# A change to a kernel

A Trainium2 kernel in raw Bass. Each change is traced through the code before it is run; then its result is given, and at the end why.

## The inputs

From the reference program:

~~~python
kernel_name = 'mk_adaln_ffn_d1_seqx_r4_cf9f3c'
_drawn_inputs = setup_inputs
def setup_inputs(seed: int=0):
    np.random.seed(seed)
    _w = jnp.asarray
    def _rec_inputs():
        import jax
        import jax.numpy as jnp
        _rk = jax.random.key(seed)
        x = -0.000125 + 0.9999 * jax.random.normal(jax.random.fold_in(_rk, 1), (128, 64, 256), jnp.float32)
        _lenS = 64 - jax.random.randint(jax.random.fold_in(_rk, 7), (128,), 0, max(1, 64 // 4) + 1, jnp.int32)
        _lenS2 = 64 - jax.random.randint(jax.random.fold_in(_rk, 8), (128,), 0, max(1, 64 // 4) + 1, jnp.int32)
        cond_1024 = 0.00513981 + 1.0024 * jax.random.normal(jax.random.fold_in(_rk, 11), (128, 256), jnp.float32)
        return (x, cond_1024)
    x, cond_1024 = _rec_inputs()
    def _L0_cond_setup():
        import jax, jax.numpy as jnp
        import numpy as np
        IN_FEATURES = 256
        OUT_FEATURES = 256
        BATCH = 32
        SEQ = 256
        EPS = 1e-08
        key = jax.random.key(seed)
        k1, k2, k3 = jax.random.split(key, 3)
        Efou = jax.random.normal(k1, (BATCH, SEQ, IN_FEATURES), dtype=jnp.float32)
        y = jax.random.normal(k2, (BATCH, IN_FEATURES), dtype=jnp.float32)
        weight = jax.random.normal(k3, (IN_FEATURES, OUT_FEATURES), dtype=jnp.float32)
        return {'Efou': Efou, 'y': y, 'weight': weight}
    _L0_cond_all = _L0_cond_setup()
    _L0_cond_in = {k: v for k, v in _L0_cond_all.items() if k in ('weight',)}
    del _L0_cond_all
    def _L0_ffn_setup():
        import jax, jax.numpy as jnp
        import numpy as np
        TOP_K = 2
        CAP_FACTOR = 1.25
        def _gelu(x):
            return 0.5 * x * (1.0 + jnp.tanh(jnp.sqrt(2.0 / jnp.pi) * (x + 0.044715 * x ** 3)))
        key = jax.random.key(seed)
        ks = jax.random.split(key, 6)
        B, S, D, F, E = (4, 512, 256, 1024, 8)
        return {'hidden_states': jax.random.normal(ks[0], (B, S, D), dtype=jnp.float32), 'wr': jax.random.normal(ks[1], (E, D), dtype=jnp.float32) * 0.02, 'w1': jax.random.normal(ks[2], (E, D, F), dtype=jnp.float32) * 0.02, 'b1': jnp.zeros((E, F), dtype=jnp.float32), 'w2': jax.random.normal(ks[3], (E, F, D), dtype=jnp.float32) * 0.02, 'b2': jnp.zeros((E, D), dtype=jnp.float32)}
    _L0_ffn_all = _L0_ffn_setup()
    _L0_ffn_in = {k: v for k, v in _L0_ffn_all.items() if k in ('wr', 'w1', 'b1', 'w2', 'b2')}
    del _L0_ffn_all
    return {'x': x, 'cond_1024': cond_1024, 'L0_cond_weight': _L0_cond_in['weight'], 'L0_ffn_wr': _L0_ffn_in['wr'], 'L0_ffn_w1': _L0_ffn_in['w1'], 'L0_ffn_b1': _L0_ffn_in['b1'], 'L0_ffn_w2': _L0_ffn_in['w2'], 'L0_ffn_b2': _L0_ffn_in['b2']}
def setup_inputs(seed=0):
    import zlib
    import numpy as np
    out = dict(_drawn_inputs(seed))
    spreads = {'L0_ffn_b1': (0.0, 0.305), 'L0_ffn_b2': (0.0, 0.1)}
    factors = {}
    for name, (base, spread) in spreads.items():
        noise = np.random.default_rng([zlib.crc32(name.encode()), seed]).standard_normal(out[name].shape)
        drawn = base * np.exp(spread * noise) if base else spread * noise
        out[name] = jnp.asarray(drawn.astype(out[name].dtype))
    for name, factor in factors.items():
        out[name] = (out[name] * factor).astype(out[name].dtype)
    return out
~~~

## The kernel

This version passes the check below. Parts that the changes do not touch are left out, as marked.

~~~python
from contextlib import ExitStack
import numpy as np
import concourse.bass as bass
from concourse import mybir
F32 = mybir.dt.float32
F32R = mybir.dt.float32r
BF16 = mybir.dt.bfloat16
F16 = mybir.dt.float16
I32 = mybir.dt.int32
ALU = mybir.AluOpType
ACT = mybir.ActivationFunctionType
AX_X = mybir.AxisListType.X
P = 128
B, S, D = 128, 64, 256
E, F, TOP_K = 8, 1024, 2
T = B * S
CAP = max(8, int(max(1, T * TOP_K // E) * 1.25))
KC = D // P
FC = F // P
# ... lines 20 to 27 left out
X_RING = 4
ROW_RING = 2
HOT_RING = 3
M_RING = 3
# ... lines 32 to 36 left out
SUBS = 3
SLOTS = SUBS * P
# ... lines 39 to 54 left out
RING = 4
# ... lines 56 to 58 left out
WCOLS = KC * F
PIECE = 512
PIECES = 2 * WCOLS // PIECE
# ... lines 62 to 66 left out
def build(nc, x, x_t, cond_t, w, wr_t, w1, b1_t, w2, b2, ident, tri, expert_low, slot_base, middle_ids, lanes, columns,
# ... lines 68 to 74 left out
    with ExitStack() as ctx:
        def sb(name, shape, dt=F32):
            return ctx.enter_context(nc.sbuf_tensor("sb_" + name, shape, dt))
        def sem(name):
            return ctx.enter_context(nc.semaphore(name))
        bank = [ctx.enter_context(nc.psum_tensor(f"bank{i}", [P, 512], F32)) for i in range(8)]
# ... lines 81 to 90 left out
        w_sb = sb("w", [P, KC, D])
        wsq_sb = sb("wsq", [P, KC, D])
        b1_sb = sb("b1", [P, E * FC])
        b2_sb = sb("b2", [P, E * D])
        warm_sb = sb("warm", [P, 1])
        b1_now = [sb(f"b1_now{u}", [P, FC]) for u in range(2)]
        empty_sb = sb("empty", [P, ROW])
        plan_sb = sb("plan_consts", [P, FULL + (E + 1) * E + 2 * E * FULL])
        early_sb = sb("early_consts", [P, 2 * EARLY_TILES])
        slot_sb = sb("slot_consts", [P, 3, TILES_E])
        steps_e = sb("steps_e", [P, E, FULL])
        more_e = sb("more_e", [P, 2, E, FULL])
        count_e = sb("count_e", [P, 2, E])
        blocks_e = sb("blocks_e", [P, 2, E])
        field_e = sb("field_e", [P, E + 1])
        sums_e = sb("sums_e", [P, 2, E + 1, E])
        before_e = sb("before_e", [P, 2, E + 1])
        plan = sb("plan", [P, 4 * (E + 1) + 1], I32)
        plan_f = sb("plan_f", [P, E + 1])
        valid = sb("valid", [P, E, TILES_E])
        upper = sb("upper", [P, E, TILES_E])
        lower_list = sb("lower_list", [P, COLS])
        ids = sb("ids", [P, EARLY_TILES + COLS], I32)
        short = sb("short", [P, EARLY_TILES])
        spare = sb("spare", [P, EARLY_TILES])
        early_ids = sb("early_ids", [P, EARLY_TILES])
        missing = sb("missing", [P, 1])
        spare_row = sb("spare_row", [P, 1], I32)
        ys_t = sb("ys_t", [P, KC, B])
        ysq_t = sb("ysq_t", [P, KC, B])
        var_t = sb("var_t", [P, KC, B])
        root_t = sb("root_t", [P, KC, B])
        tmp_t = sb("tmp_t", [P, KC, B])
        d_t = sb("d_t", [P, KC, B])
        x_in = [sb(f"x{i}", [P, KC, ROWS]) for i in range(X_RING)]
        hid_t = [sb(f"hid_t{i}", [P, KC, ROWS]) for i in range(2)]
        rows = [sb(f"rows{i}", [P, TS, ROW]) for i in range(ROW_RING)]
        RE = [P, TS, E]
        rest = sb("rest", RE)
        hit = sb("hit", RE)
        chosen = sb("chosen", [P, 2, TS, E])
        first, second = chosen[:, 0, :, :], chosen[:, 1, :, :]
        mask = sb("mask", RE, BF16)
        of_set = sb("of_set", [P, E], BF16)
        before = sb("before", [P, E], BF16)
        slot_e = sb("slot_e", RE)
        over = sb("over", RE)
        top = sb("top", [P, 2, TS])
        low = sb("low", [P, 2, TS])
        gap = sb("gap", [P, TS])
        ratio = sb("ratio", [P, TS])
        gate = sb("gate", [P, 2, TS])
        picked = sb("picked", [P, 2, TS, E])
        slot_of = sb("slot_of", [P, 2, TS])
        near = sb("near", [P, 2, TS])
# ... lines 146 to 153 stand in the diff
        add_ids = sb("add_ids", [P, SUBS], I32)
        ids_ring = sb("ids_ring", [P, 4 * SUBS], I32)
        XT = KC * SLOTS
        xt_hi = sb("xt_hi", [P, XT], F32R)
        xt_lo = sb("xt_lo", [P, XT], F32R)
        h_raw_sb = sb("h_raw", [P, RING * SLOTS])
        h_raw = [h_raw_sb[:, i * SLOTS:(i + 1) * SLOTS] for i in range(RING)]
        h_hi = [sb(f"h_hi{i}", [P, SLOTS], F32R) for i in range(RING)]
        h_lo = [sb(f"h_lo{i}", [P, SLOTS], F32R) for i in range(RING)]
        y = [sb(f"y{s}", [P, D]) for s in range(SUBS)]
        def hot_area(tile, i, n):
            size = TOP_K * n * TILES
            flat = tile[:, :].bitcast(F16)[:, i * size:(i + 1) * size]
            return flat
        def lane_area(flat):
            return flat.rearrange("p (c n j) -> p c n j", c=TOP_K, j=TILES)
        def col_area(flat):
            return flat.rearrange("p (v n b) -> p v n b", b=2, n=COLS)
        lane_ring = [lane_area(hot_area(h_raw_sb, i, P)) for i in range(HOT_RING)]
        col_ring = [col_area(hot_area(b2_sb, i, COLS)) for i in range(HOT_RING)]
        LAST_SET = GROUPS - JOINED
        def lane_hot(g):
            if g < LAST_SET:
                return lane_ring[g % HOT_RING]
            flat = hid_t[(g - LAST_SET) // 2][:, :, :].rearrange("p k n -> p (k n)").bitcast(F16)
            at = (g - LAST_SET) % 2 * (TOP_K * P * TILES)
            return lane_area(flat[:, at:at + TOP_K * P * TILES])
        def col_hot(g):
            if g < LAST_SET:
                return col_ring[g % HOT_RING]
            flat = x_in[g - LAST_SET][:, :, :].rearrange("p k n -> p (k n)").bitcast(F16)
            return col_area(flat[:, 0:TOP_K * COLS * TILES])
        cond_in = sem("cond_in")
        w_in = sem("w_in")
        const_in = sem("const_in")
        late_in = sem("late_in")
        b2_in = sem("b2_in")
        set_dve = sem("set_dve")
        pad_zero = sem("pad_zero")
        set_pe = sem("set_pe")
        set_act = sem("set_act")
        var_ready = sem("var_ready")
        d_step = sem("d_step")
        d_ready = sem("d_ready")
        zeros = sem("zeros")
        ones_set = sem("ones_set")
        xs_first = sem("xs_first")
        w_loaded = sem("w_loaded")
        x_loaded = [sem(f"x_loaded{i}") for i in range(X_RING)]
        xs_lower = sem("xs_lower")
        xs_upper = sem("xs_upper")
        m_done = sem("m_done")
        hid_lower = sem("hid_lower")
        hid_upper = sem("hid_upper")
        back_done = sem("back_done")
        row_copied = sem("row_copied")
        step = sem("step")
        gap_ready = sem("gap_ready")
        ratio_ready = sem("ratio_ready")
        mask_ready = sem("mask_ready")
        counted = sem("counted")
        pos_done = sem("pos_done")
        rows_ready = sem("rows_ready")
        lanes_found = sem("lanes_found")
        lanes_numbered = sem("lanes_numbered")
        half_counted = sem("half_counted")
        half_saved = sem("half_saved")
        third_saved = sem("third_saved")
        early_step = sem("early_step")
        early_ready = sem("early_ready")
        base_step = sem("base_step")
        rows_stored = [sem(f"rows_stored{i}") for i in range(ROW_RING)]
        slots_ready = sem("slots_ready")
        lanes_ready = sem("lanes_ready")
        cols_ready = sem("cols_ready")
        listed = sem("listed")
        ids_ready = sem("ids_ready")
        totals_read = sem("totals_read")
        plan_step = sem("plan_step")
        plan_ready = sem("plan_ready")
        out_written = sem("out_written")
        pool_paced = sem("pool_paced")
        sp_paced = sem("sp_paced")
        bias_now = sem("bias_now")
        gather_listed = sem("gather_listed")
        add_listed = sem("add_listed")
        gathered = sem("gathered")
        gathered_third = sem("gathered_third")
        t_done = sem("t_done")
        meta_done = sem("meta_done")
        w_hi_done = sem("w_hi_done")
        w_lo_done = sem("w_lo_done")
        xt_hi_done = sem("xt_hi_done")
        xt_ready = sem("xt_ready")
        h_open = sem("h_open")
# ... lines 249 to 254 stand in the diff
        added_last = sem("added_last")
        D_PARTS = (slice(0, FIRST_BATCHES), slice(FIRST_BATCHES, B))
        var_bank = bank[7][:, 0:KC * B].rearrange("p (k b) -> p k b", k=KC)
        CONSTS = 9
        LATE = 4
        SPLIT_AT = (2, 3, 4, 5)
        assert PIECES == 2 * len(SPLIT_AT)
        m_bank = [bank[0], bank[1], bank[2]]
        hid_of = [hid_lower, hid_upper]
        list_bank = bank[3]
        list_part = [list_bank[:, i * COLS:(i + 1) * COLS] for i in range(3)]
        back_bank = [bank[4], bank[5], bank[6]]
        pos_bank = bank[7]
        COUNT_AT = TS * E
        HALF_AT = COUNT_AT + E
        THIRD_AT = HALF_AT + E
# ... lines 271 to 276 stand in the diff
            all_three = eng.value_load(plan[0:1, bass.ds(e, 1)], min_val=0)
            before = all_three // 256
            return before, before + all_three % 16 + LONG_LEAST, before + all_three // 16 % 16 + LEAST
        def long_plan_of(eng, e):
            all_three = eng.value_load(plan[0:1, bass.ds(e, 1)], min_val=0)
            longs = eng.value_load(plan[0:1, bass.ds(e + 2 * (E + 1), 1)], min_val=LONG_LEAST)
            shorts = eng.value_load(plan[0:1, bass.ds(e + 3 * (E + 1), 1)], min_val=0)
            return longs, shorts, all_three % 16 + LONG_LEAST, all_three // 256 + all_three // 16 % 16 + LEAST
        def all_blocks(eng, less=0):
            at = less * (E + 1) + E
            return eng.value_load(plan[0:1, at:at + 1], min_val=256 * (E * LEAST - less * LAG)) // 256
        block = ctx.enter_context(nc.Block())
        @block.sync
        def _(sp):
            def load_x(g):
                sp.dma_start(x_in[g % X_RING][:, :, :], x_cols[g, :, :, :]).then_inc(x_loaded[g % X_RING], 16)
            def copy_x(g):
                sp.dma_start(out_copy[g, :, :], x_copy[g, :, :]).then_inc(out_written, 16)
            def load_weights(e):
                sp.dma_start(w_raw[:, 0:WCOLS].rearrange("p (k f) -> p k f", k=KC),
                             w1_rows[e, :, :, :]).then_inc(w_loaded, 16)
                sp.dma_start(w_raw[:, WCOLS:2 * WCOLS].rearrange("p (c d) -> p c d", c=FC),
                             w2_rows[e, :, :, :]).then_inc(w_loaded, 16)
            sp.dma_start(w_sb[:, :, :].rearrange("p k o -> p (k o)"), w).then_inc(w_in, 16)
            for g in range(X_RING):
                load_x(g)
            sp.wait_ge(zeros, 1)
            sp.wait_ge(set_dve, 1)
            for s in range(PAD // P):
                sp.dma_start(hidden[s * P:(s + 1) * P, :], empty_sb[:, :]).then_inc(pad_zero, 16)
                sp.dma_start(out[s * P:(s + 1) * P, :], empty_sb[:, 0:D]).then_inc(out_written, 16)
            load_weights(0)
            def store_rows(s):
                sp.wait_ge(rows_ready, s + 1)
                sp.dma_start(hidden[PAD + s * TS * P:PAD + (s + 1) * TS * P, :].rearrange("(j p) c -> p j c", p=P),
                             rows[s % ROW_RING][:, :, :]).then_inc(rows_stored[s % ROW_RING], 16)
            for g in range(X_RING, GROUPS):
                sp.wait_ge(m_done, KC * (g - X_RING + 1))
                load_x(g)
                if g == X_RING + 2:
                    for tile, src in ((plan_sb[:, :], plan_consts), (b1_sb[:, :], b1_t), (early_sb[:, :], early_consts),
                                      (slot_sb[:, :, :], slot_consts.rearrange("p (v t) -> p v t", v=3))):
                        sp.dma_start(tile, src).then_inc(late_in, 16)
                copy_x(g - X_RING)
                if g % JOINED == 2 and g >= 2 * JOINED:
                    store_rows(g // JOINED - 2)
            sp.wait_ge(t_done, 1)
            store_rows(SETS - 2)
            sp.wait_ge(listed, LAST_SET)
            sp.dma_start(b2_sb[:, :], b2.rearrange("e d -> (e d)").partition_broadcast(P)).then_inc(b2_in, 16)
            store_rows(SETS - 1)
            for g in range(GROUPS - X_RING, GROUPS):
                copy_x(g)
            sp.wait_ge(t_done, 2)
            sp.wait_ge(w_lo_done, PIECES)
# ... lines 332 to 338 left out
            sp.sem_inc(sp_paced)
            sp.wait_ge(added_last, 16 * SHORT)
        @block.gpsimd
        def _(pool):
            def list_block(k, tile, subs=SUBS):
                block_ids = ids[:, bass.ds(tile, subs)]
                pool.tensor_copy(gather_ids[:, 0:subs], block_ids)
                if subs < SUBS:
                    pool.tensor_copy(ids_ring[:, bass.ds((k % 4) * SUBS + subs, 1)], spare_row[:, :])
                pool.tensor_copy(ids_ring[:, bass.ds((k % 4) * SUBS, subs)], block_ids).then_inc(gather_listed, 1)
            def gather(sets=SETS, subs=SUBS):
                for s in range(subs):
                    pool.indirect_dma_start(
                        xg[:, s, :], None, hidden[0:PAD + sets * TS * P, :],
                        bass.IndirectOffsetOnAxis(gather_ids[:, s:s + 1], axis=0),
                    ).then_inc(gathered if s < SHORT else gathered_third, 16)
            def adds(b, subs=SUBS, last=False):
                if not isinstance(b, int) or b > 0:
                    pool.wait_ge(added, b * (16 * SUBS))
                    pool.sem_inc(pool_paced)
                pool.tensor_copy(add_ids[:, :], ids_ring[:, bass.ds((b % 4) * SUBS, SUBS)]).then_inc(add_listed, 1)
                pool.wait_ge(add_listed, b + 1)
                pool.sem_inc(pool_paced)
                if subs < SUBS and not last:
                    pool.indirect_dma_start(
                        out, bass.IndirectOffsetOnAxis(add_ids[0:FEW_ROWS, subs:subs + 1], axis=0),
                        y[subs][0:FEW_ROWS, :], None, compute_op=ALU.add,
                    ).then_inc(added, 16)
                for s in range(subs):
                    pool.wait_ge(y_ready, b * SUBS + (s + 1))
                    pool.sem_inc(pool_paced)
                    pool.indirect_dma_start(
                        out, bass.IndirectOffsetOnAxis(add_ids[:, s:s + 1], axis=0),
                        y[s][:, :], None, compute_op=ALU.add,
                    ).then_inc(added_last if last else added, 16)
            def next_block(k, tile, sets=SETS, subs=SUBS):
                pool.wait_ge(t_done, k)
                pool.sem_inc(pool_paced)
                pool.wait_ge(meta_done, k)
                pool.sem_inc(pool_paced)
                list_block(k, tile, subs)
                pool.wait_ge(gather_listed, k + 1)
                pool.sem_inc(pool_paced)
# ... lines 382 to 417 left out
        def _(pe):
            pe.wait_ge(ones_set, 1)
            for _ in range(WARM):
                pe.matmul(bank[6][:, 0:P], ones_sb[:, :], ones_sb[:, :], start=True, stop=True)
            pe.wait_ge(set_dve, 4)
            for o in range(KC):
                for k in range(KC):
                    last = pe.matmul(bank[7][:, o * B:(o + 1) * B], wsq_sb[:, k, o * P:(o + 1) * P],
                                     ysq_t[:, k, :], start=(k == 0), stop=(k == KC - 1))
            last.then_inc(set_pe, 1)
            def modulate(g):
# ... lines 429 to 433 left out
                for o in range(KC):
# ... lines 435 to 437 left out
                    for k in range(KC):
                        mm = pe.matmul(m_bank[c % M_RING][:, :], w_sb[:, k, o * P:(o + 1) * P],
                                       x_in[g % X_RING][:, k, :], start=(k == 0), stop=(k == KC - 1))
                    mm.then_inc(m_done, 1)
            def turn_back(g):
                pe.wait_ge(hid_lower, g + 1)
                pe.wait_ge(hid_upper, g + 1)
                for j in range(TILES):
# ... lines 446 to 451 left out
                    pe.matmul(tile[:, P:2 * P + E], hid_t[g % 2][:, 1, j * P:(j + 1) * P],
                              back_sb[:, P + E:2 * (P + E)], start=False, stop=True,
                              skip_group_check=True).then_inc(back_done, 1)
# ... lines 455 to 469 left out
                          before[:, :].unsqueeze(1).to_broadcast(RE), start=False, stop=True).then_inc(pos_done, 1)
            def list_slots(g):
                part = max(0, g // JOINED - 1)
                if g == 2 * JOINED:
                    pe.wait_ge(half_saved, 1)
                if g == LAST_SET:
                    pe.wait_ge(third_saved, 1)
                pe.wait_ge(lanes_numbered, g + 1)
                pe.wait_ge(cols_ready, g + 1)
                for c in range(TOP_K):
                    for j in range(TILES):
                        mm = pe.matmul(list_part[part], lane_hot(g)[:, c, :, j],
                                       col_hot(g)[:, c * (TILES // 2) + j // 2, :, j % 2],
                                       start=(g in (0, 2 * JOINED, LAST_SET) and c == 0 and j == 0),
                                       stop=(g + 1 in (2 * JOINED, LAST_SET, GROUPS) and c == TOP_K - 1 and j == TILES - 1))
                mm.then_inc(listed, 1)
            pe.wait_ge(w_in, 16)
            modulate(0)
            for g in range(1, GROUPS):
                modulate(g)
                if g == 1:
                    pe.wait_ge(const_in, 16 * CONSTS)
                first_set = g == JOINED + 1
                if g % JOINED == 1 and g > JOINED and not first_set:
                    positions(g // JOINED - 1)
                turn_back(g - 1)
                if first_set:
                    positions(0)
                if g % JOINED == 3 and g > JOINED:
                    list_slots(g - 7)
                    list_slots(g - 6)
                if g % JOINED == 0 and g > JOINED:
                    list_slots(g - 6)
                    list_slots(g - 5)
                if g == 3 * JOINED:
                    pe.wait_ge(counted, 2)
                    pe.matmul(pos_bank[:, HALF_AT:HALF_AT + E], ones_sb[:, :], before[:, :],
                              start=True, stop=True).then_inc(half_counted, 1)
                if g == GROUPS - 1:
                    pe.wait_ge(counted, 3)
                    pe.matmul(pos_bank[:, THIRD_AT:THIRD_AT + E], ones_sb[:, :], before[:, :],
                              start=True, stop=True)
            def transpose_block(subs=SUBS):
                for k in range(KC):
                    for s in range(subs):
                        mm = pe.transpose(x_bank[k][:, s * P:(s + 1) * P],
                                          xg[:, s, k * UPPER_AT:k * UPPER_AT + P], ident_sb)
                mm.then_inc(t_done, 1)
            def first_product(u, f, subs=SUBS, rows_split=None):
                h = h_bank[f % H_BANKS][:, 0:subs * P]
                for k in range(KC):
                    cols = slice(k * F + f * P, k * F + (f + 1) * P)
                    rows = slice(k * SLOTS, k * SLOTS + subs * P)
                    if rows_split is not None:
                        pe.wait_ge(xt_ready, rows_split + (k + 1))
                    pe.matmul(h, w_hi[u][:, cols], xt_hi[:, rows], start=(k == 0), stop=False)
# ... lines 526 to 531 stand in the diff
                    hi = h_hi[f % RING][:, s * P:(s + 1) * P]
                    lo = h_lo[f % RING][:, s * P:(s + 1) * P]
                    y = y_bank[s] if only is None else last_y_bank[s]
                    pe.matmul(y, hi, w_hi[u][:, cols], start=(f == 0 and (s != 1 or only is not None)), stop=False,
                              skip_group_check=True)
                    pe.matmul(y, hi, w_lo[u][:, cols], start=False, stop=False, skip_group_check=True)
                    mm = pe.matmul(y, lo, w_hi[u][:, cols], start=False, stop=(f == FC - 1), skip_group_check=True)
# ... lines 539 to 557 stand in the diff
                        if subs_next == SUBS:
                            pe.wait_ge(gathered_third, longs * 16 + 16)
                        transpose_block(subs_next)
# ... lines 561 to 583 stand in the diff
                for f in range(3, FC):
                    bank_read(b, f - 2)
                    first_product(u, f, SHORT)
                    if f == 3:
                        pe.wait_ge(y_read, b * SUBS + SUBS)
                    if f - 3 < FC - RING:
                        chunk_split(b, f - 3)
                        for s in range(SHORT):
                            second_product(u, f - 3, SHORT, only=s)
                for s in range(SHORT):
                    for f in range(FC - RING, FC):
                        chunk_split(b, f)
                        second_product(u, f, SHORT, only=s)
            pe.wait_ge(gathered, 16 * SHORT)
            pe.wait_ge(gathered_third, 16)
            pe.wait_ge(hid_lower, GROUPS)
            pe.wait_ge(hid_upper, GROUPS)
            transpose_block()
            turn_back(GROUPS - 1)
            list_slots(LAST_SET - 2)
            list_slots(LAST_SET - 1)
            pe.wait_ge(w_lo_done, PIECES)
            pe.wait_ge(xt_ready, KC)
            pe.wait_ge(row_copied, GROUPS * TILES)
            for f in range(OPEN):
                first_product(0, f)
            def expert(u, e):
                longs, shorts, n_long, end = long_plan_of(pe, e)
                so_far = longs + n_long
                with pe.Fori(longs, so_far - 1) as l:
                    one_block(u, u, l + shorts, l + 1)
                short_at = so_far + shorts
                one_block(u, u, short_at - 1, so_far, subs_next=SHORT)
                with pe.Fori(short_at, end - 1) as b:
                    one_block(u, u, b, so_far, subs=SHORT, subs_next=SHORT)
                if e == E - 1:
                    last_block(u, end - 1)
                else:
                    one_block(u, 1 - u, end - 1, so_far, PIECES * (e + 2), subs=SHORT)
            for b in range(EARLY):
                one_block(0, 0, b, b + 1)
            pe.wait_ge(plan_ready, 1)
            _, _, end = plan_of(pe, 0)
            with pe.Fori(EARLY, end - 1) as b:
                one_block(0, 0, b, b + 1)
            one_block(0, 1, end - 1, end, PIECES * 2)
            for e in range(1, E):
                expert(e % 2, e)
        @block.scalar
        def _(act):
            act.dma_start(ys_t[:, :, :].rearrange("p k b -> p (k b)"), cond_t).then_inc(cond_in, 16)
            act.wait_ge(zeros, 1)
            act.activation(warm_sb[:, :], empty_sb[:, 0:1], ACT.Sqrt)
            for at in (0, P + 2 * E):
                act.dma_start(back_sb[:, at:at + P], ident).then_inc(const_in, 16)
# ... lines 639 to 644 left out
            def scale_x(g):
                act.wait_ge(x_loaded[g % X_RING], 16 * (g // X_RING + 1))
                for i in range(GB):
                    cols = x_in[g % X_RING][:, 0, i * S:(i + 1) * S]
                    b = g * GB + i
                    ins = act.mul(cols, cols, ys_t[:, 0, b:b + 1])
# ... lines 651 to 654 left out
            def split_piece(u, i, n_loaded):
                if i == 0:
                    act.wait_ge(w_loaded, n_loaded)
                cols = slice(i * PIECE, (i + 1) * PIECE)
                act.copy(w_hi[u][:, cols], w_raw[:, cols]).then_inc(w_hi_done, 1)
# ... lines 660 to 671 left out
            def scale_hidden(g):
# ... lines 673 to 676 left out
                for i in range(GB):
                    cols = slice(i * S, (i + 1) * S)
                    b = g * GB + i
                    ins = act.mul(hid_t[g % 2][:, 0, cols], m_bank[KC * g % M_RING][:, cols], d_t[:, 0, b:b + 1])
# ... lines 681 to 702 left out
            def gelu(u, b, f, subs=SUBS):
                act.wait_ge(h_open, b * FC + (f + 1))
                for h in (h_raw[f % RING], h_hi[f % RING]):
# ... lines 706 to 708 left out
            def one_block(u, e, b, piece0, last=False, subs=SUBS):
                for f in range(FC):
                    gelu(u, b, f, subs)
                    if isinstance(b, int) and b == 0 and f == 1:
                        odds(SETS - 1)
                    if f == 6 and not last:
                        act.wait_ge(h_open, b * FC + FC)
# ... lines 716 to 718 left out
            def bias(u, e):
                act.copy(b1_now[u][:, :], b1_sb[:, bass.ds(e * FC, FC)]).then_inc(bias_now, 1)
# ... lines 721 to 748 left out
        def _(dve):
# ... lines 750 to 755 left out
            scale = 1.0 / float(np.sqrt(np.float32(D)))
# ... lines 757 to 764 left out
            def scale_x(g):
                dve.wait_ge(x_loaded[g % X_RING], 16 * (g // X_RING + 1))
                cols = x_in[g % X_RING][:, 1, :].rearrange("p (b s) -> p b s", s=S)
                dve.tensor_tensor(cols, cols, by_batch(ys_t, 1, g), ALU.mult).then_inc(xs_upper, 1)
            def scale_lower(g):
                dve.wait_ge(x_loaded[g % X_RING], 16 * (g // X_RING + 1))
                cols = x_in[g % X_RING][:, 0, :].rearrange("p (b s) -> p b s", s=S)
                dve.tensor_tensor(cols, cols, by_batch(ys_t, 0, g), ALU.mult).then_inc(xs_first, 1)
# ... lines 773 to 811 left out
            def split_piece(u, i, count):
                cols = slice(i * PIECE, (i + 1) * PIECE)
                dve.wait_ge(w_hi_done, count)
                dve.tensor_tensor(w_lo[u][:, cols], w_raw[:, cols], w_hi[u][:, cols].bitcast(F32),
# ... lines 816 to 830 left out
            def choose(s):
# ... lines 832 to 846 left out
                after(mark(dve.tensor_tensor(second, low3, over_e(low[:, 1, :]), ALU.is_equal)))
                dve.tensor_tensor(mask[:, :, :], first, second, ALU.add).then_inc(mask_ready, 1)
            def set_gates(s):
# ... lines 850 to 856 left out
                dve.sem_inc(rows_ready, 1)
# ... lines 858 to 921 left out
            few, more = slice(0, FEW), slice(FEW, EARLY_TILES)
# ... lines 923 to 984 left out
            def plan_blocks():
# ... lines 986 to 989 left out
                EF = [P, E, FULL]
                earlier = plan_sb[:, FULL:FULL + (E + 1) * E].rearrange("p (a e) -> p a e", e=E)
                adding = plan_sb[:, FULL + (E + 1) * E:].rearrange("p (v e t) -> p v e t", v=2, e=E)
                dve.tensor_tensor(steps_e[:, :, :], totals.unsqueeze(2).to_broadcast(EF),
                                  plan_sb[:, 0:FULL].unsqueeze(1).to_broadcast(EF), ALU.is_gt).then_inc(plan_step, 1)
                dve.wait_ge(plan_step, 1)
                dve.tensor_tensor(more_e[:, :, :, :], adding, steps_e[:, :, :].unsqueeze(1).to_broadcast([P, 2, E, FULL]),
                                  ALU.mult).then_inc(plan_step, 1)
                dve.wait_ge(plan_step, 2)
                dve.memset(field_e[:, E:E + 1], 0.0)
                dve.tensor_reduce(count_e[:, :, :], more_e[:, :, :, :], AX_X, ALU.add).then_inc(plan_step, 1)
                dve.wait_ge(plan_step, 3)
                dve.wait_ge(early_step, 6)
                whole(dve.tensor_scalar, plan[:, 4 * (E + 1):], missing[:, :], -1.0, float(EARLY), ALU.mult, ALU.add)
                whole(dve.tensor_scalar, spare_row[:, :], slot_sb[:, 1, SUBS - 1:SUBS], float(P), None, ALU.add)
                dve.tensor_tensor(count_e[:, :, 0:1], count_e[:, :, 0:1], missing[:, :].unsqueeze(1).to_broadcast([P, 2, 1]),
                                  ALU.add).then_inc(plan_step, 1)
                dve.wait_ge(plan_step, 4)
                dve.tensor_scalar(count_e[:, 0, 0:1], count_e[:, 0, 0:1], -float(LEAST), 0.0, ALU.add, ALU.max)
                dve.tensor_scalar(count_e[:, 1, 0:1], count_e[:, 1, 0:1], -float(LONG_LEAST), float(LEAST - LONG_LEAST),
                                  ALU.add, ALU.max).then_inc(plan_step, 1)
                dve.wait_ge(plan_step, 5)
                dve.tensor_scalar(blocks_e[:, 0, :], count_e[:, 0, :], float(LEAST), None, ALU.add)
                dve.tensor_scalar(blocks_e[:, 1, :], count_e[:, 1, :], float(LONG_LEAST), None, ALU.add)
                dve.scalar_tensor_tensor(field_e[:, 0:E], count_e[:, 0, :], 16.0, count_e[:, 1, :],
                                         ALU.mult, ALU.add).then_inc(plan_step, 1)
                dve.wait_ge(plan_step, 6)
                EB = [P, 2, E + 1, E]
                dve.tensor_tensor(sums_e[:, :, :, :], blocks_e[:, :, :].unsqueeze(2).to_broadcast(EB),
                                  earlier.unsqueeze(1).to_broadcast(EB), ALU.mult).then_inc(plan_step, 1)
                dve.wait_ge(plan_step, 7)
                dve.tensor_reduce(before_e[:, :, :], sums_e[:, :, :, :], AX_X, ALU.add).then_inc(plan_step, 1)
                dve.wait_ge(plan_step, 8)
                whole(dve.tensor_copy, plan[:, 2 * (E + 1):3 * (E + 1)], before_e[:, 1, :])
                whole(dve.tensor_tensor, plan[:, 3 * (E + 1):4 * (E + 1)], before_e[:, 0, :], before_e[:, 1, :], ALU.subtract)
                whole(dve.scalar_tensor_tensor, plan[:, 0:E + 1], before_e[:, 0, :], 256.0, field_e[:, :], ALU.mult, ALU.add)
                dve.scalar_tensor_tensor(plan_f[:, :], before_e[:, 0, :], 256.0, field_e[:, :],
                                         ALU.mult, ALU.add).then_inc(plan_step, 1)
                dve.wait_ge(plan_step, 9)
                whole(dve.tensor_scalar, plan[:, E + 1:2 * (E + 1)], plan_f[:, :], -256.0 * LAG, None, ALU.add).then_inc(plan_ready, 1)
            def split_rows(b):
                for k in range(KC):
                    rows_k = slice(k * SLOTS, (k + 1) * SLOTS)
                    dve.wait_ge(xt_hi_done, b * KC + (k + 1))
                    dve.tensor_tensor(xt_lo[:, rows_k], x_bank[k][:, 0:SLOTS], xt_hi[:, rows_k].bitcast(F32),
                                      ALU.subtract).then_inc(xt_ready, 1)
            def take_gates(b, first=False):
                if not first:
                    dve.wait_ge(y_ready, b * SUBS - SUBS)
                dve.wait_ge(t_done, b + 1)
                into = gates[:, bass.ds((b % 2) * (SUBS * E), SUBS * E)].rearrange("p (s e) -> p s e", e=E)
                dve.tensor_copy(into, xg[:, :, GATE_AT:GATE_AT + E]).then_inc(meta_done, 1)
            def split_chunk(b, f, subs=SUBS):
                cols = slice(0, subs * P)
                dve.wait_ge(gelu_done, b * FC + (f + 1))
# ... lines 1045 to 1050 stand in the diff
            split_chunk(0, 0)
            set_gates(SETS - 1)
            split_chunk(0, 1)
            find_slots(SETS - 1)
            list_third_block()
            def signals(s, subs):
                return SUBS - s if s == subs - 1 else 1
# ... lines 1058 to 1066 stand in the diff
                                  None, ALU.mult).then_inc(y_ready, signals(s, subs))
            def last_sum(e, b, s, subs):
                if s == 0:
                    dve.wait_ge(added, b * (16 * SUBS))
                gate_of = gates[:, bass.ds((b % 2) * (SUBS * E) + s * E + e, 1)]
# ... lines 1072 to 1078 stand in the diff
                for f in range(2, FC):
                    split_chunk(b, f, subs)
                    if isinstance(b, int) and b < 2 and f in (2, 4):
                        list_group(LAST_SET + 2 * b + f // 2 - 1)
                    if isinstance(b, int) and b == 1 and f == 5:
                        base_of_slots()
                    if f == 6 and not last:
                        split_rows(b + 1)
                        take_gates(b + 1, first=isinstance(b, int) and b == 0)
                    if piece0 is not None and f in SPLIT_AT:
                        i = piece0 + SPLIT_AT.index(f)
                        split_piece(1 - u, i, PIECES * (e + 1) + (i + 1))
                if isinstance(b, int) and b == 1:
                    plan_blocks()
                if not last:
                    split_chunk(b + 1, 0)
                if isinstance(b, int) and b == 0:
                    dve.wait_ge(b2_in, 16)
                for s in range(subs):
                    if last:
                        last_sum(e, b, s, subs)
                    else:
                        add_bias(e, b, s, subs)
                if not last:
                    split_chunk(b + 1, 1)
                    for s in range(subs):
                        weigh(e, b, s, subs)
            def expert(u, e, start, short_at, end, done=0):
                for j in range(done, 2):
                    one_block(u, e, start + j, j * len(SPLIT_AT))
                with dve.Fori(start + 2, short_at) as b:
                    one_block(u, e, b, None)
                if short_at is not end:
                    with dve.Fori(short_at, end) as b:
                        one_block(u, e, b, None, subs=SHORT)
            for b in range(EARLY - 1):
                one_block(0, 0, b, None)
            one_block(0, 0, EARLY - 1, 0)
            dve.wait_ge(plan_ready, 1)
            _, _, end = plan_of(dve, 0)
            expert(0, 0, EARLY - 1, end, end, done=1)
            for e in range(1, E - 1):
                start, short_at, end = plan_of(dve, e)
                expert(e % 2, e, start, short_at, end)
            start, short_at, end = plan_of(dve, E - 1)
            with dve.Fori(start, short_at) as b:
                one_block(1, E - 1, b, None)
            with dve.Fori(short_at, end - 1) as b:
                one_block(1, E - 1, b, None, subs=SHORT)
            one_block(1, E - 1, end - 1, None, last=True, subs=SHORT)
def constants():
    p = np.arange(P)
    tile = np.arange(TILES_E)
    more_than = np.arange(FULL) * P
    earlier = np.arange(E)[None, :] < np.arange(E + 1)[:, None]
# ... lines 1134 to 1152 left out
def kernel(x, cond_1024, L0_cond_weight, L0_ffn_wr, L0_ffn_w1, L0_ffn_b1, L0_ffn_w2, L0_ffn_b2):
    import concourse.bacc as bacc
    from concourse.bass_utils import run_bass_kernel_spmd
    arrays = {
        "x": x,
        "x_t": np.asarray(x).reshape(T, D).T,
        "cond_t": np.asarray(cond_1024).T.reshape(KC, P, B).transpose(1, 0, 2).reshape(P, KC * B),
        "w": np.asarray(L0_cond_weight).reshape(KC, P, D).transpose(1, 0, 2).reshape(P, KC * D),
        "wr_t": np.asarray(L0_ffn_wr).T,
        "w1": L0_ffn_w1,
        "b1_t": np.asarray(L0_ffn_b1).reshape(E, FC, P).transpose(2, 0, 1).reshape(P, E * FC),
# ... lines 1164 to 1171 left out
    out = nc.dram_tensor("out_rows", (T + PAD, D), F32, kind="ExternalOutput").ap()
    build(nc, *args, out)
    r = run_bass_kernel_spmd(nc, [arrays], core_ids=[0])
    return r.results[0]["out_rows"][PAD:].reshape(B, S, D)
~~~

## The check

Each version is built for the chip and then run in the instruction-level simulator with its race detector on. The run must end, and the outputs must be finite and agree with the reference within bounds. A version can fail by a data race, a semaphore race, a deadlock, NaN or inf, wrong values, a read of memory that it has not written, or a refusal by the build. The simulator fills memory that was never written with NaN and refuses most reads of bytes that still belong to an earlier tile. The race detector takes semaphore waits and drains, with what follows from them, as order. Queue order serves between TensorE's matmuls and transposes, except in the row-tile case below; on another engine it does not order a compute instruction's write after an earlier compute instruction's read, whatever the distance. It also counts as data races, when nothing orders them, two engines on one PSUM bank and 32-partition quadrant, reads included; two matmuls from different row tiles of one tiling mode into one bank and quadrant; and two Pool instructions in which different Q7 cores both read or both write the same 16 partitions, the cores being counted from each operand's start partition. A wait on an engine's compute instruction covers its earlier compute instructions. Most reads of SBUF or PSUM bytes last written under another tensor's name are refused, padding included.

## Change 1, to the kernel above

~~~diff
--- before.py
+++ after.py
@@ -146,8 +146,9 @@
         col_of = [sb(f"col_of{u}", [P, JOINED, 2, TILES], F16) for u in range(2)]
         lane_of = [sb(f"lane_of{u}", [P, 2, TS], F16) for u in range(2)]
         w_raw = sb("w_raw", [P, 2 * WCOLS])
-        w_hi = [sb(f"w_hi{u}", [P, 2 * WCOLS], F32R) for u in range(2)]
-        w_lo = [sb(f"w_lo{u}", [P, 2 * WCOLS], F32R) for u in range(2)]
+        w_both = [sb(f"w_both{u}", [P, 2, 2 * WCOLS], F32R) for u in range(2)]
+        w_hi = [w_both[u][:, 0, :] for u in range(2)]
+        w_lo = [w_both[u][:, 1, :] for u in range(2)]
         xg = sb("xg", [P, SUBS, ROW])
         gates = sb("gates", [P, 2 * SUBS * E])
         gather_ids = sb("gather_ids", [P, SUBS], I32)
@@ -249,6 +250,7 @@
         gelu_done = sem("gelu_done")
         h_ready = sem("h_ready")
         y_done = sem("y_done")
+        y_half = sem("y_half")
         y_read = sem("y_read")
         y_ready = sem("y_ready")
         added = sem("added")
@@ -271,6 +273,7 @@
         x_bank = [bank[0], bank[1]]
         y_bank = [bank[2][:, 0:D], bank[2][:, 256:256 + D], bank[6][:, 0:D]]
         last_y_bank = [y_bank[0], y_bank[2]]
+        wide_bank = [bank[2], bank[6], bank[7]]
         h_bank = [bank[4], bank[5]]
         out_filled = 16 * (PAD // P + GROUPS)
         def plan_of(eng, e):
@@ -526,6 +529,19 @@
                     pe.matmul(h, w_hi[u][:, cols], xt_lo[:, rows], start=False, stop=False)
                     mm = pe.matmul(h, w_lo[u][:, cols], xt_hi[:, rows], start=False, stop=(k == KC - 1))
                 mm.then_inc(h_open, 1)
+            def second_wide(u, f, b, subs):
+                cols = slice(WCOLS + f * D, WCOLS + (f + 1) * D)
+                for s in range(subs):
+                    if f == 0:
+                        pe.wait_ge(y_read, b * SUBS + (SUBS if isinstance(b, int) else s + 1))
+                    hi = h_hi[f % RING][:, s * P:(s + 1) * P]
+                    lo = h_lo[f % RING][:, s * P:(s + 1) * P]
+                    pe.matmul(wide_bank[s][:, :].rearrange("p (v d) -> p v d", v=2), hi, w_both[u][:, :, cols],
+                              start=(f == 0), stop=False, skip_group_check=True)
+                    mm = pe.matmul(wide_bank[s][:, 0:D], lo, w_hi[u][:, cols], start=False, stop=(f == FC - 1),
+                                   skip_group_check=True)
+                    if f == FC - 1:
+                        mm.then_inc(y_done, SUBS - s if s == subs - 1 else 1)
             def second_product(u, f, subs=SUBS, only=None):
                 cols = slice(WCOLS + f * D, WCOLS + (f + 1) * D)
                 for s in range(subs) if only is None else (only,):
@@ -539,19 +555,27 @@
                     if f == FC - 1 and only is not None:
                         mm.then_inc(y_done, 1)
                     elif f == FC - 1 and s > 0:
-                        mm.then_inc(y_done, SUBS - subs + 1)
+                        mm.then_inc(y_done, SUBS - s)
             def bank_read(b, f):
                 pe.wait_ge(gelu_done, b * FC + (f + 1))
             def chunk_split(b, f):
                 pe.wait_ge(h_ready, b * FC + (f + 1))
             TURN = 3
             def one_block(u, u_next, b, longs, weights=None, subs=SUBS, subs_next=SUBS):
+                wide = not isinstance(b, int) or b >= 2
+                def second(f):
+                    if wide:
+                        second_wide(u, f, b, subs)
+                    else:
+                        second_product(u, f, subs)
+                if isinstance(b, int) and b == 2:
+                    pe.wait_ge(plan_step, 1)
                 bank_read(b, 0)
                 first_product(u, 2, subs)
                 for f in range(3, FC):
                     bank_read(b, f - 2)
                     first_product(u, f, subs)
-                    if f == 3:
+                    if f == 3 and not wide:
                         pe.wait_ge(y_read, b * SUBS + SUBS)
                     if f - 3 == TURN and u_next is not None:
                         pe.wait_ge(gathered, b * (16 * SHORT) + 32 * SHORT)
@@ -561,23 +585,23 @@
                     if isinstance(b, int) and b == 0 and f == 3:
                         positions(SETS - 1)
                     chunk_split(b, f - 3)
-                    second_product(u, f - 3, subs)
+                    second(f - 3)
                     if isinstance(b, int) and b < 2 and f >= 6:
                         list_slots(LAST_SET + 2 * b + f - 6)
                 chunk_split(b, FC - 3)
-                second_product(u, FC - 3, subs)
+                second(FC - 3)
                 if u_next is not None:
                     if weights is not None:
                         pe.wait_ge(w_lo_done, weights)
                     bank_read(b, FC - 2)
                     first_product(u_next, 0, subs_next, rows_split=b * KC + KC)
                 chunk_split(b, FC - 2)
-                second_product(u, FC - 2, subs)
+                second(FC - 2)
                 if u_next is not None:
                     bank_read(b, FC - 1)
                     first_product(u_next, 1, subs_next)
                 chunk_split(b, FC - 1)
-                second_product(u, FC - 1, subs)
+                second(FC - 1)
             def last_block(u, b):
                 bank_read(b, 0)
                 first_product(u, 2, SHORT)
@@ -1045,6 +1069,7 @@
                 dve.tensor_tensor(h_lo[f % RING][:, cols], h_raw[f % RING][:, cols],
                                   h_hi[f % RING][:, cols].bitcast(F32), ALU.subtract).then_inc(h_ready, 1)
             dve.sem_inc(y_read, SUBS)
+            dve.sem_inc(y_half, 2 * SUBS)
             split_rows(0)
             take_gates(0, first=True)
             choose(SETS - 1)
@@ -1058,9 +1083,17 @@
             def add_bias(e, b, s, subs):
                 if s == 0 and (not isinstance(b, int) or b > 0):
                     dve.wait_ge(added, b * (16 * SUBS))
-                dve.wait_ge(y_done, b * 2 + max(s, 1))
-                dve.tensor_tensor(y[s][:, :], y_bank[s], b2_sb[:, bass.ds(e * D, D)],
-                                  ALU.add).then_inc(y_read, signals(s, subs))
+                if isinstance(b, int) and b < 2:
+                    dve.wait_ge(y_done, b * SUBS + max(s + 1, 2))
+                    dve.tensor_tensor(y[s][:, :], y_bank[s], b2_sb[:, bass.ds(e * D, D)],
+                                      ALU.add).then_inc(y_read, signals(s, subs))
+                else:
+                    dve.wait_ge(y_done, b * SUBS + (s + 1))
+                    dve.tensor_tensor(y[s][:, :], wide_bank[s][:, 0:D], b2_sb[:, bass.ds(e * D, D)],
+                                      ALU.add).then_inc(y_half, signals(s, subs))
+                    dve.wait_ge(y_half, b * SUBS + (s + signals(s, subs)))
+                    dve.tensor_tensor(y[s][:, :], y[s][:, :], wide_bank[s][:, D:2 * D],
+                                      ALU.add).then_inc(y_read, signals(s, subs))
             def weigh(e, b, s, subs):
                 dve.wait_ge(y_read, b * SUBS + (SUBS + s + signals(s, subs)))
                 dve.tensor_scalar(y[s][:, :], y[s][:, :], gates[:, bass.ds((b % 2) * (SUBS * E) + s * E + e, 1)],
@@ -1072,7 +1105,7 @@
                 dve.tensor_scalar(y[s][:, :], b2_sb[:, bass.ds(e * D, D)], gate_of, None,
                                   ALU.mult).then_inc(y_read, signals(s, subs))
                 dve.wait_ge(y_read, b * SUBS + (SUBS + s + signals(s, subs)))
-                dve.wait_ge(y_done, b * 2 + (s + 1))
+                dve.wait_ge(y_done, b * SUBS + (s + 1))
                 dve.scalar_tensor_tensor(y[s][:, :], last_y_bank[s], gate_of, y[s][:, :], ALU.mult,
                                          ALU.add).then_inc(y_ready, signals(s, subs))
             def one_block(u, e, b, piece0, last=False, subs=SUBS):
~~~

### Trace

1. The diff, hunk by hunk.
   - SBUF: `w_hi` and `w_lo` become views of `w_both[u]`, `[P, 2, 2 * WCOLS]` F32R.
   - New semaphore `y_half`.
   - New list `wide_bank` = banks 2, 6 and 7.
   - New `second_wide` on PE: a 512-column matmul over both halves of `w_both`, then a 256-column one; it waits on `y_read` and increments `y_done`.
   - `second_product`: the `y_done` increment becomes `SUBS - s`.
   - `one_block` on PE: `wide` for all but blocks 0 and 1, a `plan_step` wait at block 2, and the `y_read` wait at f = 3 kept only for narrow blocks.
   - DVE: `y_half` starts at `2 * SUBS`; `add_bias` gets two adds for wide blocks; `last_sum` waits on `b * SUBS`.

2. Weights. WCOLS = 2·1024 = 2048. The old pairs took 4 tensors of 4096·4 = 16 KiB; the new ones take 2 of 32 KiB, so the space is equal. `w_hi[u][:, cols]` slices a view of plane 0, and `w_lo` one of plane 1. ACT `split_piece` writes plane 0 and DVE writes plane 1, both as F32R under the name w_both. PE reads plane 1 only after `pe.wait_ge(w_lo_done, weights)` (or `PIECES` for expert 0), and PIECES covers all 4096 columns. `second_product` read the same `w_lo` columns at the same point in a block, so the span of reads that a later overwrite must respect does not grow.

3. Operand legality of the wide matmul. The moving operand `w_both[u][:, :, cols]` is `[128, 2, 256]`, partitions in dim 0, then steps of 4096 and 1 element. The output view of `wide_bank[s]` is `[128, 2, 256]` fp32 = 2048 bytes. The Trainium skill's PSUM page limits one output to one 2 KiB bank of 512 fp32 columns, and this fills exactly one. It is legal.

4. Accumulation. At f = 0 `start=(f == 0)` clears the bank's bits and overwrites all 512 columns: left hi·w_hi, right hi·w_lo. Then lo·w_hi adds to columns 0:256 with start False. For f = 1 to 7 both accumulate. Left plus right is the same three products as before. Does a missing `stop` on the right half matter? The skill says that `last_mm` has no observable effect, and `skip_group_check=True` is given. Each s has a bank of its own, so one start cannot clear another group's bits.

5. Bank 7. Who else uses it? `pos_bank` and, much earlier, `var_bank`. The last PE write there is in `positions(SETS - 1)`, block 0. DVE reads of counts printed here run up to `totals` in the op of `plan_blocks` that carries `plan_step` 1; `base_of_slots` precedes it on DVE at block 1, f = 5. PE at block 2 does `pe.wait_ge(plan_step, 1)`, which covers those earlier DVE instructions. The later lines of `plan_blocks` work from `steps_e` and SBUF. The definition of `totals` is left out; no printed line reads bank 7 later. Bank 6 as `back_bank` and for the warm-up is past before block 0, where the narrow code already writes it.

6. Can the `plan_step` wait deadlock? DVE runs `plan_blocks` after the f loop of block 1 and before `split_chunk(2, 0)`. Its f loop needs gelu for block 1, whose products PE has issued before block 2. PE's block 1 waits on `h_ready` up to chunk 7, which that loop gives before `plan_blocks`. `split_rows(2)` at f = 6 also precedes it. Nothing printed there needs PE's block 2, so the wait is met.

7. `y_done` by hand. Narrow block 0, subs 3: s = 0 gives nothing, s = 1 gives 2, s = 2 gives 1; total 3. DVE waits `max(s + 1, 2)`: 2, 2, 3. Both halves of bank 2 are finished at 2, so no read meets a PE write in that bank. Wide, subs 3: 1, 1, 1. Wide, subs 2: 1, then SUBS - 1 = 2, total 3. DVE waits 3b+1, 3b+2, 3b+3. The last block gives 1 and 1, and `last_sum` waits 3b+1 and 3b+2. All agree; the skill states that matmuls complete in program order, so the lo increment covers the wide matmul.

8. `y_read` by hand. It starts at 3 and each block adds 3 (subs 2: 1 then 2). Before block b it is 3b+3 when all reads of b-1 are done. Wide with a register b waits 3b+s+1 before touching bank s, which means the s-th second add of block b-1. Block 2, as an integer, waits 9 for every s: the full wait is needed, since narrow block 1 held s = 0 and s = 1 both in bank 2, and s = 2 in bank 6, which block 2 writes for s = 1.

9. Could block 2 come as a register, with the loose wait 3b+1 = 7? That needs EARLY = 2, a line left out. The diff's integer `b == 2` branch and `list_third_block` agree with three early blocks; nothing printed shows EARLY = 2, so no fault is established. From block 3 on, block b-1 is wide and the bank mapping matches. After a two-sub block bank 7 is idle, and its share of `y_read` is made up by the double increment. `last_block` waits the full 3b+3 before it starts banks 2 and 6.

10. DVE against PE on which blocks are wide. DVE calls `one_block` with integer `start + j` = EARLY for expert 0 where PE uses a Fori register. DVE tests `b < 2`, so EARLY ≥ 2 is wide on both sides. They agree.

11. `y_half`. It starts at 6. Block 2: after s = 0 it is 7, and the wait is 6+0+1 = 7; s = 1 gives 8; s = 2 gives 9. With subs 2 at block b: 3b+1, then 3b+3, and the wait is 3b+1+2. All increments and waits are on DVE, each wait following its increment and needing every one so far, so no other increment can meet it early. The last block leaves it unused.

12. The two adds. Each has one PSUM input and one SBUF input, as the PSUM page requires. The second reads `y[s]` after the `y_half` wait, which closes the same-engine read-after-write, and carries `y_read` itself. `weigh` waits `y_read` at 3b+3+s+signals, so after the second add. The first write of `y[s]` follows `added` ≥ 48b from s = 0.

13. Deadlock in the moved `y_read` wait. PE at f = 3 first waits `chunk_split(b, 0)`; DVE gives that by `split_chunk(b + 1, 0)` ahead of its adds, of PE the adds need only its finished block, and `split_chunk(b + 1, 1)` follows. The order is consistent.

14. Weighing. Counts, banks and orders close in every printed line. The riskiest access is the wide write into bank 7, closed by `pe.wait_ge(plan_step, 1)`; next is the bank 2 change of layout at block 2, closed by the full `y_read` wait of 9. What remains is the unseen EARLY and unseen readers of bank 7. The forecast is a pass.

Verdict before the run: it passes the check (chance of passing: 82 in 100).

### Result

The version passed the check. It also gave the right result on a Trainium2 chip.

## Why change 1 passed

A near version failed with a data race:

~~~text
PsumBankConflict: PSUM bank conflict (core 0): PE WRITE(bank2) and the earlier DVE READ(bank2) both use PSUM bank 2, partitions 0-31, and nothing orders them: the earlier instruction is DVE instruction #301 and engine PE is only synchronized with DVE instructions through #300.
Prior Instruction I-9784 : DVE TensorTensor wait:S[y_done]>=5 out=[dt.float32@sb_y1_set:[[256, 128], [1, 256]]] in=[dt.float32@bank2_set+256:[[512, 128], [1, 256]], dt.float32@sb_b2_set:[[2048, 128], [1, 256]]] op=AluOpType.add  update:S[y_read]++1
[cut]
~~~

From that version to this one:

~~~diff
--- before.py
+++ after.py
@@ -534,5 +534,5 @@
                 for s in range(subs):
                     if f == 0:
-                        pe.wait_ge(y_read, b * SUBS + (s + 1))
+                        pe.wait_ge(y_read, b * SUBS + (SUBS if isinstance(b, int) else s + 1))
                     hi = h_hi[f % RING][:, s * P:(s + 1) * P]
                     lo = h_lo[f % RING][:, s * P:(s + 1) * P]
~~~

The most fragile place is the change of bank layout at block 2. Narrow block 1 keeps s = 0 and s = 1 side by side in `bank[2]`, while wide block 2 writes all 512 columns of `wide_bank[0]`, which is `bank[2]`, for s = 0 alone.

`y_read` starts at 3 and reaches 6 after block 0. Block 1's three adds take it to 7, 8 and 9. The near version waited `b * SUBS + (s + 1)` = 7 before the first wide matmul, which covers only the s = 0 add.

The message names the next add: it waits `S[y_done]>=5`, which is 1·3 + max(2, 2) for block 1, s = 1, and reads `bank2_set+256` into `sb_y1_set`. It is DVE instruction #301, and PE was synchronized only through #300.

The line `(SUBS if isinstance(b, int) else s + 1)` raises the wait to 9, so all three adds come first. As what the two both use, the message names only the bank and its partitions; here the wide write also covers the columns that the add reads. The check counts any two engines on one bank and quadrant, and the skill's PSUM page states that on the chip even accesses to disjoint columns collide. Register-numbered blocks keep the looser wait, safe because the block before is wide and each s has its own bank.

The trace in hindsight. Step 8 decided it: it found that block 2 needs the full wait, in part because block 1 held s = 0 and s = 1 in bank 2, which is the fault in the near version's message. Step 14 put bank 7 first among the risks and this wait second; the near version's run shows the second one breaking. Step 9 rested on the value of EARLY, a left-out line; that the integer branch alone cures the race shows block 2 arrives as an integer on PE. Step 5 rested on unseen users of bank 7; the pass shows no conflict there in the simulator.

To carry over. When a change spreads results that shared a PSUM bank over banks of their own, check at the first block in the new layout that the writer waits for every read of the old bank, not only the read with the same index.
